# Causal masking of key-side attention scores: cleared on GpSimd after the activation, instead of added by PE mask matmuls, for pairs outside the expert spans

A Trainium2 kernel in raw Bass, reviewed for correctness before it was run.

## The reference

~~~python
import numpy as np
import jax
import jax.numpy as jnp
def _softmax(x, axis=-1):
    return jax.nn.softmax(x, axis=axis)
def _gelu(x):
    return jax.nn.gelu(x, approximate=True)
def _silu(x):
    return jax.nn.silu(x)
def _sigmoid(x):
    return jax.nn.sigmoid(x)
def _layernorm(x, axis=-1, eps=1e-05):
    m = jnp.mean(x, axis=axis, keepdims=True)
    v = jnp.var(x, axis=axis, keepdims=True)
    return (x - m) / jnp.sqrt(v + eps)
def _scatter_add(tgt, idx, src, axis=0):
    return tgt.at[idx].add(src)
def _segment_sum(src, seg, n):
    return jax.ops.segment_sum(src, seg, n)
kernel_name = 'mk_prb_d2_jaxref_r4_fd5a7d'
def setup_inputs(seed: int=0):
    np.random.seed(seed)
    _w = jnp.asarray
    def _L0_attn_setup():
        import jax, jax.numpy as jnp
        import numpy as np
        B, T, D = (2, 512, 256)
        H = 16
        HD = D // H
        DL = 128
        NR = 64
        EPS = 1.1920929e-07
        def _rms_norm(x, w):
            ms = jnp.mean(jnp.square(x), axis=-1, keepdims=True)
            return x * jax.lax.rsqrt(ms + EPS) * w
        key = jax.random.key(seed)
        ks = jax.random.split(key, 10)
        s = 0.02
        return {'x': jax.random.normal(ks[0], (B, T, D), dtype=jnp.float32), 'W_DQ': jax.random.normal(ks[1], (DL, HD), dtype=jnp.float32) * s, 'W_UQ': jax.random.normal(ks[2], (HD, DL), dtype=jnp.float32) * s, 'W_DKV': jax.random.normal(ks[3], (2 * DL, HD), dtype=jnp.float32) * s, 'W_UKV': jax.random.normal(ks[4], (2 * HD, 2 * DL), dtype=jnp.float32) * s, 'W_QR': jax.random.normal(ks[5], (NR, HD), dtype=jnp.float32) * s, 'W_KR': jax.random.normal(ks[6], (NR, HD), dtype=jnp.float32) * s, 'W_O': jax.random.normal(ks[7], (HD, HD), dtype=jnp.float32) * s, 'q_norm_w': jnp.ones((HD,), dtype=jnp.float32), 'k_norm_w': jnp.ones((HD,), dtype=jnp.float32)}
    _L0_attn_in = _L0_attn_setup()
    def _L0_ffn_setup():
        import jax, jax.numpy as jnp
        import numpy as np
        SWIGLU_ALPHA = 1.702
        SWIGLU_LIMIT = 7.0
        TOP_K = 4
        key = jax.random.key(seed)
        k = jax.random.split(key, 5)
        B, S, D, E, I = (2, 256, 256, 8, 512)
        return {'hidden_states': jax.random.normal(k[0], (B, S, D), dtype=jnp.float32), 'router_weight': jax.random.normal(k[1], (E, D), dtype=jnp.float32) * 0.02, 'router_bias': jnp.zeros((E,), dtype=jnp.float32), 'gate_up_proj': jax.random.normal(k[2], (E, 2 * I, D), dtype=jnp.float32) * 0.02, 'gate_up_proj_bias': jnp.zeros((E, 2 * I), dtype=jnp.float32), 'down_proj': jax.random.normal(k[3], (E, D, I), dtype=jnp.float32) * 0.02, 'down_proj_bias': jnp.zeros((E, D), dtype=jnp.float32)}
    _L0_ffn_in = _L0_ffn_setup()
    def _L1_attn_setup():
        import jax, jax.numpy as jnp
        import numpy as np
        B, L, D, H = (2, 512, 256, 16)
        HD = D // H
        NEG = -1000000000.0
        def sparsemax(z):
            n = z.shape[-1]
            z_sorted = jnp.flip(jnp.sort(z, axis=-1), axis=-1)
            cssv = jnp.cumsum(z_sorted, axis=-1)
            r = jnp.arange(1, n + 1, dtype=z.dtype)
            support = 1.0 + r * z_sorted > cssv
            k = jnp.sum(support, axis=-1, keepdims=True)
            cssv_k = jnp.take_along_axis(cssv, k - 1, axis=-1)
            tau = (cssv_k - 1.0) / k.astype(z.dtype)
            return jnp.maximum(z - tau, 0.0)
        key = jax.random.key(seed)
        ks = jax.random.split(key, 5)
        s = 1.0 / np.sqrt(D)
        return {'x': jax.random.normal(ks[0], (B, L, D), dtype=jnp.float32), 'Wq': jax.random.normal(ks[1], (D, D), dtype=jnp.float32) * s, 'Wk': jax.random.normal(ks[2], (D, D), dtype=jnp.float32) * s, 'Wv': jax.random.normal(ks[3], (D, D), dtype=jnp.float32) * s, 'Wo': jax.random.normal(ks[4], (D, D), dtype=jnp.float32) * s}
    _L1_attn_in = _L1_attn_setup()
    def _L1_ffn_setup():
        import jax, jax.numpy as jnp
        import numpy as np
        B, S, D = (2, 512, 256)
        H, HKV = (16, 4)
        HD = D // H
        F, E, K = (512, 8, 2)
        THETA = 10000.0
        EPS = 1e-05
        def _rmsnorm(x, w):
            return x * jax.lax.rsqrt(jnp.mean(x * x, axis=-1, keepdims=True) + EPS) * w
        def _rope_cos_sin(seq_len, head_dim, theta):
            inv_freq = 1.0 / theta ** (jnp.arange(0, head_dim, 2, dtype=jnp.float32) / head_dim)
            freqs = jnp.arange(seq_len, dtype=jnp.float32)[:, None] * inv_freq
            return (jnp.cos(freqs), jnp.sin(freqs))
        def _apply_rope(x, cos, sin):
            x1, x2 = jnp.split(x, 2, axis=-1)
            c = cos[None, :, None, :]
            s = sin[None, :, None, :]
            return jnp.concatenate([x1 * c - x2 * s, x2 * c + x1 * s], axis=-1)
        key = jax.random.key(seed)
        ks = jax.random.split(key, 12)
        s = 0.02
        return {'hidden_states': jax.random.normal(ks[0], (B, S, D), jnp.float32), 'ln1_w': 1.0 + 0.1 * jax.random.normal(ks[1], (D,), jnp.float32), 'ln2_w': 1.0 + 0.1 * jax.random.normal(ks[2], (D,), jnp.float32), 'Wq': s * jax.random.normal(ks[3], (D, H * HD), jnp.float32), 'Wk': s * jax.random.normal(ks[4], (D, HKV * HD), jnp.float32), 'Wv': s * jax.random.normal(ks[5], (D, HKV * HD), jnp.float32), 'Wo': s * jax.random.normal(ks[6], (H * HD, D), jnp.float32), 'Wr': s * jax.random.normal(ks[7], (D, E), jnp.float32), 'Wg': s * jax.random.normal(ks[8], (E, D, F), jnp.float32), 'Wu': s * jax.random.normal(ks[9], (E, D, F), jnp.float32), 'Wd': s * jax.random.normal(ks[10], (E, F, D), jnp.float32)}
    _L1_ffn_in = _L1_ffn_setup()
    _d = {'L0_attn_x': _L0_attn_in['x'], 'L0_attn_W_DQ': _L0_attn_in['W_DQ'], 'L0_attn_W_UQ': _L0_attn_in['W_UQ'], 'L0_attn_W_DKV': _L0_attn_in['W_DKV'], 'L0_attn_W_UKV': _L0_attn_in['W_UKV'], 'L0_attn_W_QR': _L0_attn_in['W_QR'], 'L0_attn_W_KR': _L0_attn_in['W_KR'], 'L0_attn_W_O': _L0_attn_in['W_O'], 'L0_attn_q_norm_w': _L0_attn_in['q_norm_w'], 'L0_attn_k_norm_w': _L0_attn_in['k_norm_w'], 'L0_ffn_router_weight': _L0_ffn_in['router_weight'], 'L0_ffn_router_bias': _L0_ffn_in['router_bias'], 'L0_ffn_gate_up_proj': _L0_ffn_in['gate_up_proj'], 'L0_ffn_gate_up_proj_bias': _L0_ffn_in['gate_up_proj_bias'], 'L0_ffn_down_proj': _L0_ffn_in['down_proj'], 'L0_ffn_down_proj_bias': _L0_ffn_in['down_proj_bias'], 'L1_attn_Wq': _L1_attn_in['Wq'], 'L1_attn_Wk': _L1_attn_in['Wk'], 'L1_attn_Wv': _L1_attn_in['Wv'], 'L1_attn_Wo': _L1_attn_in['Wo'], 'L1_ffn_ln1_w': _L1_ffn_in['ln1_w'], 'L1_ffn_ln2_w': _L1_ffn_in['ln2_w'], 'L1_ffn_Wq': _L1_ffn_in['Wq'], 'L1_ffn_Wk': _L1_ffn_in['Wk'], 'L1_ffn_Wv': _L1_ffn_in['Wv'], 'L1_ffn_Wo': _L1_ffn_in['Wo'], 'L1_ffn_Wr': _L1_ffn_in['Wr'], 'L1_ffn_Wg': _L1_ffn_in['Wg'], 'L1_ffn_Wu': _L1_ffn_in['Wu'], 'L1_ffn_Wd': _L1_ffn_in['Wd']}
    _x0 = _d['L0_attn_x']
    _d['L0_attn_x'] = jax.random.normal(jax.random.fold_in(jax.random.key(seed), 1), (8, 512, 256), dtype=_x0.dtype)
    del _x0
    return _d
def reference(L0_attn_x, L0_attn_W_DQ, L0_attn_W_UQ, L0_attn_W_DKV, L0_attn_W_UKV, L0_attn_W_QR, L0_attn_W_KR, L0_attn_W_O, L0_attn_q_norm_w, L0_attn_k_norm_w, L0_ffn_router_weight, L0_ffn_router_bias, L0_ffn_gate_up_proj, L0_ffn_gate_up_proj_bias, L0_ffn_down_proj, L0_ffn_down_proj_bias, L1_attn_Wq, L1_attn_Wk, L1_attn_Wv, L1_attn_Wo, L1_ffn_ln1_w, L1_ffn_ln2_w, L1_ffn_Wq, L1_ffn_Wk, L1_ffn_Wv, L1_ffn_Wo, L1_ffn_Wr, L1_ffn_Wg, L1_ffn_Wu, L1_ffn_Wd):
    def _L0_attn_ref(x, W_DQ, W_UQ, W_DKV, W_UKV, W_QR, W_KR, W_O, q_norm_w, k_norm_w):
        import jax, jax.numpy as jnp
        import numpy as np
        B, T, D = (2, 512, 256)
        H = 16
        HD = D // H
        DL = 128
        NR = 64
        EPS = 1.1920929e-07
        def _rms_norm(x, w):
            ms = jnp.mean(jnp.square(x), axis=-1, keepdims=True)
            return x * jax.lax.rsqrt(ms + EPS) * w
        b, t, d = x.shape
        scale = HD ** (-0.5)
        xh = x.reshape(b, t, H, HD).transpose(0, 2, 1, 3)
        c_q = jnp.einsum('bhtd,ld->bhtl', xh, W_DQ)
        q_c = jnp.einsum('bhtl,dl->bhtd', c_q, W_UQ)
        q_c_norm = _rms_norm(q_c, q_norm_w)
        q_r = jnp.einsum('bhtd,rd->bhtr', q_c_norm, W_QR)
        q = jnp.concatenate([q_c_norm, q_r], axis=-1)
        c_kv = jnp.einsum('bhtd,ld->bhtl', xh, W_DKV)
        kv = jnp.einsum('bhtl,dl->bhtd', c_kv, W_UKV)
        k_c, v_c = (kv[..., :HD], kv[..., HD:])
        k_c_norm = _rms_norm(k_c, k_norm_w)
        k_r = jnp.einsum('bhtd,rd->bhtr', xh, W_KR)
        k = jnp.concatenate([k_c_norm, k_r], axis=-1)
        scores = jnp.einsum('bhqd,bhkd->bhqk', q, k) * scale
        causal = jnp.triu(jnp.full((t, t), -jnp.inf, dtype=scores.dtype), k=1)
        attn = jax.nn.softmax(scores + causal, axis=-1)
        ctx = jnp.einsum('bhqk,bhkd->bhqd', attn, v_c)
        out = jnp.einsum('bhtd,od->bhto', ctx, W_O)
        return out.transpose(0, 2, 1, 3).reshape(b, t, d)
    def _L0_ffn_ref(hidden_states, router_weight, router_bias, gate_up_proj, gate_up_proj_bias, down_proj, down_proj_bias):
        import jax, jax.numpy as jnp
        import numpy as np
        SWIGLU_ALPHA = 1.702
        SWIGLU_LIMIT = 7.0
        TOP_K = 4
        B, S, D = hidden_states.shape
        E = router_weight.shape[0]
        x = hidden_states.reshape(-1, D)
        N = x.shape[0]
        logits = x @ router_weight.T + router_bias
        topk_logits, topk_idx = jax.lax.top_k(logits, TOP_K)
        topk_w = jax.nn.softmax(topk_logits.astype(jnp.float32), axis=-1)
        combine = jnp.zeros((N, E), dtype=jnp.float32)
        combine = combine.at[jnp.arange(N)[:, None], topk_idx].set(topk_w)
        gate_up = jnp.einsum('nd,ejd->nej', x, gate_up_proj) + gate_up_proj_bias
        gate, up = jnp.split(gate_up, 2, axis=-1)
        gate = jnp.minimum(gate, SWIGLU_LIMIT)
        up = jnp.clip(up, -SWIGLU_LIMIT, SWIGLU_LIMIT)
        act = (up + 1.0) * gate * jax.nn.sigmoid(SWIGLU_ALPHA * gate)
        out = jnp.einsum('nei,edi->ned', act, down_proj) + down_proj_bias
        y = jnp.einsum('ned,ne->nd', out, combine.astype(out.dtype))
        return y.reshape(B, S, D)
    def _L1_attn_ref(x, Wq, Wk, Wv, Wo):
        import jax, jax.numpy as jnp
        import numpy as np
        B, L, D, H = (2, 512, 256, 16)
        HD = D // H
        NEG = -1000000000.0
        def sparsemax(z):
            n = z.shape[-1]
            z_sorted = jnp.flip(jnp.sort(z, axis=-1), axis=-1)
            cssv = jnp.cumsum(z_sorted, axis=-1)
            r = jnp.arange(1, n + 1, dtype=z.dtype)
            support = 1.0 + r * z_sorted > cssv
            k = jnp.sum(support, axis=-1, keepdims=True)
            cssv_k = jnp.take_along_axis(cssv, k - 1, axis=-1)
            tau = (cssv_k - 1.0) / k.astype(z.dtype)
            return jnp.maximum(z - tau, 0.0)
        b, l, d = x.shape
        def proj(W):
            return jnp.einsum('bld,ed->ble', x, W).reshape(b, l, H, HD).transpose(0, 2, 1, 3)
        q, k, v = (proj(Wq), proj(Wk), proj(Wv))
        scores = jnp.einsum('bhqd,bhkd->bhqk', q, k) / np.sqrt(HD)
        causal = jnp.tril(jnp.ones((l, l), dtype=bool))
        scores = jnp.where(causal, scores, NEG)
        attn = sparsemax(scores)
        out = jnp.einsum('bhqk,bhkd->bhqd', attn, v)
        out = out.transpose(0, 2, 1, 3).reshape(b, l, d)
        return jnp.einsum('bld,ed->ble', out, Wo)
    def _L1_ffn_ref(hidden_states, ln1_w, ln2_w, Wq, Wk, Wv, Wo, Wr, Wg, Wu, Wd):
        import jax, jax.numpy as jnp
        import numpy as np
        B, S, D = (2, 512, 256)
        H, HKV = (16, 4)
        HD = D // H
        F, E, K = (512, 8, 2)
        THETA = 10000.0
        EPS = 1e-05
        def _rmsnorm(x, w):
            return x * jax.lax.rsqrt(jnp.mean(x * x, axis=-1, keepdims=True) + EPS) * w
        def _rope_cos_sin(seq_len, head_dim, theta):
            inv_freq = 1.0 / theta ** (jnp.arange(0, head_dim, 2, dtype=jnp.float32) / head_dim)
            freqs = jnp.arange(seq_len, dtype=jnp.float32)[:, None] * inv_freq
            return (jnp.cos(freqs), jnp.sin(freqs))
        def _apply_rope(x, cos, sin):
            x1, x2 = jnp.split(x, 2, axis=-1)
            c = cos[None, :, None, :]
            s = sin[None, :, None, :]
            return jnp.concatenate([x1 * c - x2 * s, x2 * c + x1 * s], axis=-1)
        b, s, d = hidden_states.shape
        residual = hidden_states
        h = _rmsnorm(hidden_states, ln1_w)
        q = (h @ Wq).reshape(b, s, H, HD)
        k = (h @ Wk).reshape(b, s, HKV, HD)
        v = (h @ Wv).reshape(b, s, HKV, HD)
        cos, sin = _rope_cos_sin(s, HD, THETA)
        q = _apply_rope(q, cos, sin)
        k = _apply_rope(k, cos, sin)
        rep = H // HKV
        k = jnp.repeat(k, rep, axis=2)
        v = jnp.repeat(v, rep, axis=2)
        scores = jnp.einsum('bqhd,bkhd->bhqk', q, k) / np.sqrt(HD).astype(np.float32)
        causal = jnp.tril(jnp.ones((s, s), dtype=bool))
        scores = jnp.where(causal[None, None], scores, jnp.finfo(scores.dtype).min)
        attn = jax.nn.softmax(scores, axis=-1)
        ctx = jnp.einsum('bhqk,bkhd->bqhd', attn, v).reshape(b, s, H * HD)
        attn_out = ctx @ Wo
        h = jnp.clip(residual + attn_out, -100.0, 100.0)
        residual = h
        hn = _rmsnorm(h, ln2_w)
        flat = hn.reshape(b * s, d)
        logits = flat @ Wr
        probs = jax.nn.softmax(logits, axis=-1)
        topv, topi = jax.lax.top_k(probs, K)
        topv = topv / jnp.sum(topv, axis=-1, keepdims=True)
        w = jnp.sum(jax.nn.one_hot(topi, E, dtype=flat.dtype) * topv[..., None], axis=1)
        g = jnp.einsum('td,edf->etf', flat, Wg)
        u = jnp.einsum('td,edf->etf', flat, Wu)
        a = jax.nn.silu(g) * u
        o = jnp.einsum('etf,efd->etd', a, Wd)
        moe_out = jnp.einsum('te,etd->td', w, o).reshape(b, s, d)
        out = jnp.clip(residual + moe_out, -100.0, 100.0)
        return out
    x = L0_attn_x
    xn = _layernorm(x, axis=-1)
    x = x + _L0_attn_ref(xn, L0_attn_W_DQ, L0_attn_W_UQ, L0_attn_W_DKV, L0_attn_W_UKV, L0_attn_W_QR, L0_attn_W_KR, L0_attn_W_O, L0_attn_q_norm_w, L0_attn_k_norm_w) + _L0_ffn_ref(xn, L0_ffn_router_weight, L0_ffn_router_bias, L0_ffn_gate_up_proj, L0_ffn_gate_up_proj_bias, L0_ffn_down_proj, L0_ffn_down_proj_bias)
    xn = _layernorm(x, axis=-1)
    x = x + _L1_attn_ref(xn, L1_attn_Wq, L1_attn_Wk, L1_attn_Wv, L1_attn_Wo) + _L1_ffn_ref(xn, L1_ffn_ln1_w, L1_ffn_ln2_w, L1_ffn_Wq, L1_ffn_Wk, L1_ffn_Wv, L1_ffn_Wo, L1_ffn_Wr, L1_ffn_Wg, L1_ffn_Wu, L1_ffn_Wd)
    return x
_drawn_inputs = setup_inputs
def setup_inputs(seed=0):
    import zlib
    import numpy as np
    out = dict(_drawn_inputs(seed))
    spreads = {'L0_attn_q_norm_w': (1.0, 0.6),
     'L0_attn_k_norm_w': (1.0, 0.6),
     'L0_ffn_router_bias': (0.0, 0.1),
     'L0_ffn_gate_up_proj_bias': (0.0, 0.404),
     'L0_ffn_down_proj_bias': (0.0, 0.1)}
    factors = {'L0_attn_W_DQ': 8.0,
     'L0_attn_W_UQ': 8.0,
     'L0_attn_W_DKV': 8.0,
     'L0_attn_W_UKV': 8.0,
     'L0_attn_W_QR': 8.0,
     'L0_attn_W_KR': 8.0,
     'L0_attn_W_O': 8.0,
     'L1_ffn_ln1_w': 8.0,
     'L1_ffn_ln2_w': 8.0,
     'L1_ffn_Wq': 8.0,
     'L1_ffn_Wk': 8.0,
     'L1_ffn_Wv': 8.0,
     'L1_ffn_Wo': 8.0,
     'L1_ffn_Wr': 7.968,
     'L1_ffn_Wg': 6.982,
     'L1_ffn_Wu': 6.92,
     'L1_ffn_Wd': 6.9,
     'L1_attn_Wq': 8.0,
     'L1_attn_Wk': 7.973,
     'L1_attn_Wv': 7.683,
     'L1_attn_Wo': 7.723}
    for name, (base, spread) in spreads.items():
        noise = np.random.default_rng([zlib.crc32(name.encode()), seed]).standard_normal(out[name].shape)
        drawn = base * np.exp(spread * noise) if base else spread * noise
        out[name] = jnp.asarray(drawn.astype(out[name].dtype))
    for name, factor in factors.items():
        out[name] = (out[name] * factor).astype(out[name].dtype)
    return out
~~~

## The kernel before

This version passed the check below.

Parts that the change does not touch are left out, as marked.

~~~python
from contextlib import ExitStack
import numpy as np
import concourse.bass as bass
from concourse import mybir
P = 128
F32 = mybir.dt.float32
F32R = mybir.dt.float32r
BF16 = mybir.dt.bfloat16
I32 = mybir.dt.int32
ALU = mybir.AluOpType
ACT = mybir.ActivationFunctionType
AX = mybir.AxisListType
RMAX = bass.bass_isa.ReduceOp.max
B, T, D = 8, 512, 256
H, HD = 16, 16
HKV = 4
E, F = 8, 512
NT = T // P
DC = D // P
FC = F // P
NP = H // 2
NTOK = B * T
CHOICES = (4, 2)
TS = 256
XR = D + E
BLOCKS = NTOK // TS + 1
PAD_BLOCKS = 16
ROWS = (E * BLOCKS + PAD_BLOCKS) * TS
GU, DN = DC * 2 * F, FC * D
GB = 2 * GU + 16
TABLE = 80
TILES = tuple(NTOK * k // TS + E - 1 for k in CHOICES)
FIRST_TILE = (0, TILES[0])
PIECES = (15, 6)
SPANS = tuple((a, a - -6 * t // n) for a, t, n in zip((21, 138), TILES, PIECES))
FIRST_GATHERS = 55
PARTS = (slice(0, 4), slice(4, 10), slice(10, H))
FIRST_SCATTERS = (10, 5, 5, 10, 10, 8, 10, 5, 5, 5, 5, 10, 12, 12, 12, 4)
KINDS = ["mla"] * B + ["gqa"] * B + ["spm"] * B
SCATTERS = ((), (), (0,), (1,), (2,), (3, 4), (5,), (6, 7))
SW = 64
SHIFT = 3 * HD
MASKED = -1.0e30
LN_EPS, QK_EPS, RMS_EPS = 1e-5, 1.1920929e-07, 1e-5
ALPHA, LIMIT = 1.702, 7.0
NEWTON = 21
ROOT_START = float(0x5F3759DF)
ROOTED = (1, 2, B - 1)
Q_UNITS = []
K_UNITS = []
for _j in range(2):
    Q_UNITS += [[(_j, 3, 0, 512)], [(_j, 2, 0, 384), (_j, 0, 384, 128)], [(_j, 1, 0, 256)]]
    K_UNITS += [[(_j, 0, 0, 512)], [(_j, 3, 0, 128), (_j, 1, 128, 384)], [(_j, 2, 0, 256)]]
NU = len(Q_UNITS)
PT_AT = {0: 0, 2: 512, 3: 768, 1: 896}
PT_W = 1280
class Chain:
    def __init__(self, eng, sem):
        self.eng, self.sem, self.n = eng, sem, 0
    def __call__(self, ins):
        self.n += 1
        ins.then_inc(self.sem, 1)
        self.eng.wait_ge(self.sem, self.n)
class Ring:
    def __init__(self, banks, releases, last):
        self.banks, self.releases, self.last = banks, releases, last
        self.uses, self.turn = 0, 0
        self.by = {engine: 0 for engine in releases}
        self.at, self.count, self.former, self.place = {}, {}, {}, {}
    def add(self, name, engine):
        bank = self.banks[self.turn % len(self.banks)]
        self.turn += 1
        self.uses += 1
        self.by[engine] += 1
        self.at[name], self.count[name], self.place[name] = self.uses, self.by[engine], bank
        self.former[name] = self.last.get(bank.name)
        self.last[bank.name] = (self.releases[engine], self.by[engine])
    def change(self, banks):
        self.banks, self.turn = banks, 0
    def bank(self, name):
        return self.place[name]
    def full(self, name):
        return self.at[name]
class Area:
    def __init__(self, nc, at):
        self.nc, self.at = nc, at
    def __call__(self, name, shape, dt=F32):
        size = 2 if dt == BF16 else 4
        for n in shape[1:]:
            size *= n
        made = self.nc.alloc_sbuf_tensor_at(name, shape, dt, offset=self.at)
        self.at += -(-size // 32) * 32
        return made
def bcast(ap, axis, n):
    shape = list(ap.shape)
    shape.insert(axis, n)
    return ap.unsqueeze(axis).broadcast_to(shape)
def program(nc, dram, outs):
    ctx = ExitStack()
    with ctx:
        build(nc, dram, outs, ctx)
def build(nc, dram, outs, ctx):
    def sb(name, shape, dt=F32, stack=ctx):
        if stack is not ctx:
            name = f"{name}_{nc.next_id()}"
        return stack.enter_context(nc.sbuf_tensor(name, shape, dt))
# ... lines 107 to 109 left out
    x1_dram = nc.dram_tensor("x1_scratch", [NTOK, D], F32).ap()
    z_dram = nc.dram_tensor("z_scratch", [NTOK, D], F32).ap()
    xs_dram = nc.dram_tensor("xs_scratch", [ROWS, XR], F32).ap()
    ys_dram = nc.dram_tensor("ys_scratch", [TILES[0] * TS, D], F32).ap()
    wu_dram = [nc.dram_tensor(f"wu{i}_scratch", [E, P, GB], F32).ap() for i in range(2)]
    wd_dram = [nc.dram_tensor(f"wd{i}_scratch", [E, P, 2 * DN], F32).ap() for i in range(2)]
# ... lines 116 to 119 left out
    banks = [ctx.enter_context(nc.psum_tensor(f"bank{i}", [P, 512], F32)) for i in range(8)]
# ... lines 121 to 141 left out
    V = [sb(f"V{i}", [P, NT, H, HD + 1]) for i in range(2)]
# ... lines 143 to 147 left out
    def sem_maker():
        made = []
        def new(name):
            s = nc.alloc_semaphore(f"{name}_{nc.next_id()}")
# ... lines 152 to 198 left out
    def table_scratch(make, layer):
        k = CHOICES[layer]
        return {
# ... lines 202 to 204 left out
            "past": make("past", [P, TABLE, E]),
            "which": make("which", [P, 3, TABLE]),
            "at": make("at", [P, 2, B * NT * k]),
            "beyond": make("beyond", [P, B * NT * k, E]),
            "move": make("move", [P, 2, E]),
        }
    def tabulate_on(dve, chain, scratch, empty, cleared, tabled):
        n, over, below, past = (scratch[name] for name in ("n", "over", "below", "past"))
        which = scratch["which"]
        dve.memset(empty[:, :, :], 0.0).then_inc(cleared, 1)
        dve.tensor_copy(ends[:, :], running[:, :]).then_inc(cleared, 1)
# ... lines 216 to 221 left out
        chain(dve.tensor_tensor(past[:, :, :], bcast(count[:, :], 2, E), bcast(n[:, 3, :], 1, TABLE), ALU.is_ge))
        chain(dve.tensor_reduce(which[:, 0, :], past[:, :, :], AX.X, ALU.add))
        chain(dve.tensor_tensor(past[:, :, :], past[:, :, :], bcast(n[:, 3, :], 1, TABLE), ALU.mult))
        chain(dve.reduce_max(which[:, 1, :], past[:, :, :], AX.X))
        chain(dve.tensor_tensor(which[:, 2, :], count[:, :], which[:, 1, :], ALU.subtract))
        chain(dve.scalar_tensor_tensor(which[:, 2, :], which[:, 0, :], float(BLOCKS), which[:, 2, :], ALU.mult,
                                       ALU.add))
        chain(dve.tensor_scalar(which[:, 2, :], which[:, 2, :], float(E * BLOCKS + PAD_BLOCKS - 1), None, ALU.min))
        chain(dve.tensor_scalar(which[:, 0, :], which[:, 0, :], float(E - 1), None, ALU.min))
        dve.tensor_copy(table[:, 0, :], which[:, 2, :]).then_inc(tabled, 1)
        dve.tensor_copy(table[:, 1, :], which[:, 0, :]).then_inc(tabled, 1)
    def compact_slots(dve, chain, layer, scratch, tabled):
        k = CHOICES[layer]
        own = slots[layer][:, 0:B * NT, :].rearrange("p n k -> p (n k)")
        n, at, beyond, move = (scratch[name] for name in ("n", "at", "beyond", "move"))
        chain(dve.tensor_copy(at[:, 0, :], own))
        chain(dve.scalar_tensor_tensor(move[:, 0, :], n[:, 2, :], float(TS), first[:, :], ALU.mult, ALU.subtract))
        chain(dve.tensor_copy(move[:, 1, :], move[:, 0, :]))
        chain(dve.tensor_tensor(move[:, 1, 1:E], move[:, 0, 1:E], move[:, 0, 0:E - 1], ALU.subtract))
        chain(dve.tensor_tensor(beyond[:, :, :], bcast(at[:, 0, :], 2, E), bcast(first[:, :], 1, B * NT * k), ALU.is_ge))
        chain(dve.tensor_tensor(beyond[:, :, :], beyond[:, :, :], bcast(move[:, 1, :], 1, B * NT * k), ALU.mult))
        chain(dve.tensor_reduce(at[:, 1, :], beyond[:, :, :], AX.X, ALU.add))
        chain(dve.tensor_tensor(at[:, 0, :], at[:, 0, :], at[:, 1, :], ALU.add))
        dve.tensor_copy(own, at[:, 0, :]).then_inc(tabled, 1)
        dve.tensor_copy(running[:, :], first[:, :]).then_inc(tabled, 1)
        dve.wait_ge(tabled, 4)
    def pipeline(kinds, its, mems, em=None, boot=None, general=False):
        new, done = sem_maker()
        nb = len(kinds)
        steps = nb * NP
        start = {kind: kinds.index(kind) for kind in kinds}
        rows_at = [sum(kind != "gqa" for kind in kinds[:n + 1]) for n in range(nb)]
        def loc(n):
            return n - start[kinds[n]]
        def is_at(n, kind):
            return 0 <= n < nb and kinds[n] == kind
        def key_pair(G):
            return G - G % (NP // HKV) if kinds[G // NP] == "gqa" else G
        key_pairs = sorted({key_pair(G) for G in range(steps)})
        key_at = {G: key_pairs.index(key_pair(G)) for G in range(steps)}
        plan = {}
        for layer, (a, b) in enumerate(SPANS if em else ()):
            work = []
            for s in range(FIRST_TILE[layer], FIRST_TILE[layer] + TILES[layer] + 1):
                cur, prev = s < FIRST_TILE[layer] + TILES[layer], s > FIRST_TILE[layer]
                ups = [[("gate", s, m), ("up", s, m)] if cur else [] for m in range(2)]
                downs = [[("down", s - 1, m)] if prev else [] for m in range(2)]
                if layer == 0:
                    work += ups[0] + ups[1][:1] + downs[0] + ups[1][1:] + downs[1]
                else:
                    work += ups[0] + downs[0] + ups[1] + downs[1]
            for G in range(a, b):
                own = work[PIECES[layer] * (G - a):PIECES[layer] * (G - a + 1)]
                plan[G] = [own[len(own) * q // 6:len(own) * (q + 1) // 6] for q in range(6)]
        begins, ends_at = [a for a, _ in SPANS], [b for _, b in SPANS]
        def grouped_at(n):
            return is_at(n, "gqa") or is_at(n + 1, "gqa")
        def by_power(n):
            return sum(m not in ROOTED for m in range(n + 1))
        def moments(n):
            return norms[:, loc(n), :] if kinds[n] == "mla" else stats[n % 2]
        def stats_of(n):
            return sum(m == 0 or kinds[m] != "mla" for m in range(n + 1))
        def layer_of(s):
            return int(s >= FIRST_TILE[1])
        def last_tile(s):
            return s + 1 in (FIRST_TILE[1], FIRST_TILE[1] + TILES[1])
        def tiles_to(s):
            return FIRST_TILE[layer_of(s)] + TILES[layer_of(s)]
        wide, narrow = (banks[0:4], banks[4:8]), (banks[0:2], banks[5:8])
        last = {}
        x_full, x_act, x_dve = new("x_full"), new("x_act"), new("x_dve")
        s_full, s_act, s_dve = new("s_full"), new("s_act"), new("s_dve")
        first_banks = (banks[0:2], banks[2:8]) if general else wide
        X = Ring(first_banks[0], {"act": x_act, "dve": x_dve}, last)
        S = Ring(first_banks[1], {"act": s_act, "dve": s_dve}, last)
        dve_step, pool_step, pt_ready = new("dve_step"), new("pool_step"), new("pt_ready")
        rows_in = new("rows_in")
        var_ready, std_ready, xn_ready = new("var_ready"), new("std_ready"), new("xn_ready")
        k_half, stack_ready, shift_ready = new("k_half"), new("stack_ready"), new("shift_ready")
        proj_ready = {kind: new(f"proj_{kind}") for kind in start}
        if "mla" in start:
            hs_full, hs_used = new("hs_full"), new("hs_used")
            mla_ready, qk_ms, qk_std, qk_first, mla_out = (
                new("mla_ready"), new("qk_ms"), new("qk_std"), new("qk_first"), new("mla_out"))
        if "gqa" in start:
            ms_ready, rms_ready, gqa_ready, ctx_ready, h_ready = (
                new("ms_ready"), new("rms_ready"), new("gqa_ready"), new("ctx_ready"), new("h_ready"))
            sq_ready, hms_ready, hstd_ready, hn_ready = (
                new("sq_ready"), new("hms_ready"), new("hstd_ready"), new("hn_ready"))
            sel_ready, lg_ready, exp_ready = new("sel_ready"), new("lg_ready"), new("exp_ready")
            comb_ready, w_ready, slot_ready = new("comb_ready"), new("w_ready"), new("slot_ready")
            moved, gathered = [new(f"moved{i}") for i in range(2)], [new(f"gathered{i}") for i in range(2)]
            raw_in, hi_ready, lo_ready, parts_out = new("raw_in"), new("hi_ready"), new("lo_ready"), new("parts_out")
            x1_saved = [new(f"x1_saved{i}") for i in range(3)]
        if "spm" in start:
            res_in, z_stored, w_in, wo_in = new("res_in"), new("z_stored"), new("w_in"), new("wo_in")
            flagged = new("flagged")
# ... lines 320 to 359 left out
        with block as block:
            @block.tensor
            def _(pe):
# ... lines 363 to 387 left out
                    if m == 0 and side == 0:
                        pe.wait_ge(x_dve, X.count[f"Xs{s}"])
                    claim(bank)
                    if g >= 1:
                        pe.wait_ge(used, g)
                    for h in range(2):
                        if h and m == 0 and side == 1 and not last_tile(s):
                            turn_x(s + 1)
                        terms = [(part, x, k) for part, x in ((0, em["xh"]), (0, em["xl"]), (GU // 2, em["xh"]))
                                 for k in range(DC)]
                        for n, (part, x, k) in enumerate(terms):
                            col = GU * m + part + 2 * TS * k + TS * side + P * h
                            mm = pe.matmul(bank[:, TS * h:TS * (h + 1)], gu[:, col:col + P],
                                           x[s % 2][:, TS * k:TS * (k + 1)],
                                           start=(n == 0), stop=(n == len(terms) - 1))
                    mm.then_inc(full, 1)
                def down(s, half):
                    if half == 0:
                        pe.wait_ge(dn_in[s % 2], 16 * (s // 2 + 1))
                    pe.wait_ge(al_ready, 2 * (s + 1))
                    claim(down_bank)
                    if s or half:
                        pe.wait_ge(y_used, 2 * s + half)
                    dn = em["dn"][s % 2]
                    terms = [(a, part, j) for a, part in ((em["ah"], 0), (em["ah"], DN), (em["al"], 0))
                             for j in range(FC)]
                    for n, (a, part, j) in enumerate(terms):
                        tok = TS * (j % 2) + P * half
                        mm = pe.matmul(down_bank[:, D * half:D * (half + 1)], a[s % 2][:, j // 2, tok:tok + P],
                                       dn[:, part + D * j:part + D * (j + 1)],
                                       start=(n == 0), stop=(n == len(terms) - 1))
                    mm.then_inc(y_full, 1)
                def experts(G, q, some=slice(None)):
                    for what, s, i in plan[G][q][some]:
                        if what == "gate":
                            up(s, i, 0)
                        elif what == "up":
                            up(s, i, 1)
                        else:
                            down(s, i)
                def scores(which, G, units):
                    mem = mems[kinds[G // NP]]
                    bare = which == "k" and G in plan
                    masks_last = which == "q" and len(S.banks) == len(units)
                    side = 0 if which == "q" else 1
                    def mask(u, start):
                        unit = (Q_UNITS if which == "q" else K_UNITS)[u]
                        diag = min(first + (P * blk if which == "q" else 0) for _, blk, first, _ in unit)
                        return pe.matmul(S.bank((which, G, u))[:, diag:diag + P * len(unit)], ident_bf[:, :],
                                         masks_bf[:, side, 0:len(unit), :].rearrange("p n k -> p (n k)"),
                                         start=start, stop=not start, skip_group_check=True)
                    for u in units:
                        name = (which, G, u)
                        S.add(name, "dve" if which == "q" else "act")
                        if S.former[name]:
                            pe.wait_ge(*S.former[name])
                        bank = S.bank(name)
                        unit = (Q_UNITS if which == "q" else K_UNITS)[u]
                        if not bare and not masks_last:
                            mask(u, True)
                        for n, (j, blk, first, width) in enumerate(unit):
                            begin = n == 0 and (bare or masks_last)
                            end = n == len(unit) - 1 and not masks_last
                            ks = mem["ksT"][key_at[G] % 2][j]
                            if which == "q":
                                mm = pe.matmul(bank[:, first:first + width], mem["qsT"][:, P * blk:P * (blk + 1)],
                                               ks[:, 0:width], start=begin, stop=end, skip_group_check=True)
                            else:
                                mm = pe.matmul(bank[:, first:first + width], ks[:, P * blk:P * (blk + 1)],
                                               mem["qaT"][:, T - width:T], start=begin, stop=end, skip_group_check=True)
                        if not masks_last:
                            mm.then_inc(s_full, 1)
                    if masks_last:
                        for u in units:
                            mask(u, False).then_inc(s_full, 1)
                def turn_rows(n):
                    pe.wait_ge(xn_ready, NT * (n + 1))
                    rows_from = mems[kinds[n]]["hrow" if kinds[n] == "gqa" else "xb"]
                    for c in range(DC):
                        turn(f"Tx{n}.{c}", "act", [rows_from[:, t, P * c:P * (c + 1)] for t in range(NT)])
                def project(n, t):
                    kind = kinds[n]
                    pe.wait_ge(x_act, X.count[f"Tx{n}.1"])
                    tok, w = slice(P * t, P * (t + 1)), mems[kind]["w"]
                    if kind == "mla":
                        for c, part in enumerate("ab"):
                            bank = take(f"proj{n}.{t}{part}", "act")
                            pe.matmul(bank[:, :], xT[:, c, tok], w[:, :, :].rearrange("p m o -> p (m o)"),
                                      start=True, stop=True).then_inc(x_full, 1)
                        return
                    cols = 512 if kind == "spm" else 384
                    if kind == "spm" and loc(n) == 0 and t == 0 and not general:
                        pe.wait_ge(w_in, 32)
                    bank = take(f"proj{n}.{t}a", "act")
                    for c in range(DC):
                        mm = pe.matmul(bank[:, 0:cols], xT[:, c, tok], w[:, c, 0:cols], start=(c == 0), stop=(c == 1))
                    mm.then_inc(x_full, 1)
                    if kind == "spm":
                        bank = take(f"proj{n}.{t}b", "act")
                        for c in range(DC):
                            mm = pe.matmul(bank[:, 0:D], xT[:, c, tok], w[:, c, 512:768], start=(c == 0), stop=(c == 1))
                        mm.then_inc(x_full, 1)
                def turn_q(name, G):
                    qs = mems[kinds[G // NP]]["qst"][G % 2]
                    turn(name, "act", [qs[:, t, :, :].rearrange("p j n -> p (j n)") for t in range(NT)])
                def turn_qk(G):
                    pe.wait_ge(stack_ready, G + 1)
                    turn_q(f"Tq{G}", G)
                    if key_pair(G) != G:
                        return
                    ks = mems[kinds[G // NP]]["kst"]
                    turn(f"Tk{G}", "act", [ks[:, t, :, :].rearrange("p j n -> p (j n)") for t in range(NT)])
                def shifted(G):
                    pe.wait_ge(shift_ready, G + 1)
                    turn_q(f"Ta{G}", G)
                def keys_in(G):
                    pe.wait_ge(x_act, X.count[f"Tk{G}" if key_pair(G) == G else f"Tq{G}"])
                    pe.wait_ge(k_half, key_at[G] + 1)
                def outputs(G):
                    n, p = divmod(G, NP)
                    pt = mems[kinds[n]]["pt"]
                    if G in plan:
                        pe.wait_ge(pt_ready, 4 * (1 + sorted(plan).index(G)))
                    else:
                        pe.wait_ge(s_act, S.count[("k", G, NU - 1)])
                    bank = take(f"O{G}", "act")
                    for kbs in ((0, 1), (3, 2)):
                        for j in range(2):
                            for half, kb in enumerate(kbs):
                                h = 2 * p + j
                                vh = h // (H // HKV) if kinds[n] == "gqa" else h
                                q0 = 32 * (2 * j + half)
                                mm = pe.matmul(bank[q0:q0 + HD + 1, P * kb:T], V[n % 2][:, kb, vh, :],
                                               pt[:, j, PT_AT[kb]:PT_AT[kb] + T - P * kb],
                                               start=(kb < 2), stop=(kb >= 2), skip_group_check=True)
                    mm.then_inc(x_full, 1)
                def outputs_by_rows(G):
                    pe.wait_ge(x_act, X.count[f"O{G}"])
                    oT = mems[kinds[G // NP]]["oT"]
                    turn(f"N{G}", "dve", [oT[:, P * t:P * (t + 1)] for t in range(NT)])
                def turn_context(n):
                    if kinds[n] == "spm":
                        pe.wait_ge(x_dve, X.count[f"N{NP * (n + 1) - 1}"])
                    else:
                        pe.wait_ge(ctx_ready, loc(n) + 1)
                    ctxt = mems[kinds[n]]["ctxt"][n % 2]
                    for c in range(DC):
                        turn(f"Tc{n}.{c}", "act", [ctxt[:, t, P * c:P * (c + 1)] for t in range(NT)])
                def attention_out(n):
                    mem = mems[kinds[n]]
                    pe.wait_ge(x_act, X.count[f"Tc{n}.1"])
                    if is_at(n, "spm") and loc(n) == 0 and not general:
                        pe.wait_ge(wo_in, 16)
                    for i in range(2):
                        bank = take(f"Y{n}.{i}", "dve")
                        for t in (2 * i, 2 * i + 1):
                            for c in range(DC):
                                mm = pe.matmul(bank[:, D * (t % 2):D * (t % 2 + 1)], mem["cT"][:, c, P * t:P * (t + 1)],
                                               mem["wo"][:, c, :], start=(c == 0), stop=(c == 1))
                        mm.then_inc(x_full, 1)
                def turn_hidden(n):
                    pe.wait_ge(hn_ready, NT * (loc(n) + 1))
                    xw = mems["gqa"]["xw"][n % 2]
                    for c in range(DC):
                        turn(f"Th{n}.{c}", "act", [xw[:, t, P * c:P * (c + 1)] for t in range(NT)])
# ... lines 553 to 602 left out
                def pair_with_experts(G):
                    n, p = divmod(G, NP)
                    nxt = n + 1 < nb
                    shifted(G)
                    if G and G - 1 not in plan:
                        outputs(G - 1)
                    if G:
                        outputs_by_rows(G - 1)
                    if G in begins:
                        use(narrow)
                        turn_x(FIRST_TILE[begins.index(G)])
                    experts(G, 0)
                    pe.wait_ge(x_act, X.count[f"Ta{G}"])
# ... lines 616 to 642 left out
                    if G + 1 in ends_at:
                        tiles = 2 * tiles_to(plan[G][5][-1][1])
                        last[gate_bank.name] = (g_used, tiles)
                        last[up_bank.name] = (a_ready, tiles)
                        last[down_bank.name] = (y_used, tiles)
                        use(wide)
                def pair_alone(G):
# ... lines 650 to 677 left out
                    if n + 1 < nb and p == 1 and grouped_at(n):
                        turn_rows(n + 1)
                    if G and G - 1 not in plan:
                        outputs(G - 1)
                    pe.wait_ge(x_act, X.count[f"Ta{G}"])
# ... lines 683 to 725 left out
                for G in range(steps):
                    if G in plan:
                        pair_with_experts(G)
                    else:
# ... lines 730 to 735 left out
            def _(sp):
# ... lines 737 to 786 left out
                def experts(G, q, some=slice(None)):
                    for what, s, i in plan[G][q][some]:
                        if what == "up" and i == 0 and s == FIRST_TILE[layer_of(s)]:
                            load_x(s + 2)
# ... lines 791 to 904 left out
                for G in range(steps):
                    n, p = divmod(G, NP)
                    if G in plan:
                        for q in range(6):
                            experts(G, q)
# ... lines 910 to 959 left out
            def _(pool):
# ... lines 961 to 966 left out
                def experts(G, q, some=slice(None)):
                    for what, s, i in plan[G][q][some]:
                        if what == "up":
                            low(2 * s + i)
                def stack(G):
# ... lines 972 to 1015 left out
                    pool.tensor_copy(ks[:, :, :, HD:2 * HD], ks[:, :, :, 0:HD]).then_inc(stack_ready, 1)
                def clear(G, j):
                    pt = mems[kinds[G // NP]]["pt"]
                    pool.wait_ge(s_act, S.count[("k", G, NU // 2 * (j + 1) - 1)])
                    for first, size in ((0, 1024), (768, 256)):
                        blocks = pt[:, j, first:first + size].rearrange("p (n q) -> p n q", n=2)[:, :, 0:P]
                        pool.affine_select(out=blocks, in_=blocks, pattern=[[0, 2], [1, P]], compare_op=ALU.is_ge, fill=0.0,
                                           base=0, channel_multiplier=-1).then_inc(pt_ready, 1)
                def row_std(n):
                    small = moments(n)
# ... lines 1026 to 1065 left out
                def add_outputs(b, k):
                    if b == 0 and k == 0:
                        for i in range(2):
                            pool.wait_ge(y_out[i], layer_done[1][i])
                    if b >= 4 or k:
                        pool.wait_ge(added[b % 4], 16 * NT * (CHOICES[1] * (b // 4) + k))
                    for t in range(NT):
                        at = bass.IndirectOffsetOnAxis(slots[1][:, NT * b + t, k:k + 1], 0)
                        pool.indirect_dma_start(acc[:, NT * b + t, :], None, ys_dram, at,
                                                compute_op=ALU.add).then_inc(added[b % 4], 16)
                def route_std(b):
                    small = norms[:, b, :]
                    pool.wait_ge(r_var, b)
                    pool.tensor_tensor(small[:, 4:8], small[:, 0:4], minus_half[:, 0:NT], ALU.pow).then_inc(r_std, 1)
                def route_scatter(b, t, k):
                    if t == 0 and k == 0:
                        pool.wait_ge(r_rows, NT * (b + 1))
                        pool.wait_ge(r_w, b + 1)
                        pool.wait_ge(r_slot, b + 1)
                    where = bass.IndirectOffsetOnAxis(slots[0][:, NT * b + t, k:k + 1], 0)
                    pool.indirect_dma_start(xs_dram, where, ro["rows"][b % 4][:, t, :], None).then_inc(scattered[b % 4], 16)
                def paced(G):
                    return ("q", G + 1, NU - 1), ("k", G, NU // 2 - 1), ("k", G, NU - 1)
                if boot:
                    pool.wait_ge(halves_ready, 1)
                row_std(0)
                if kinds[0] == "mla":
                    for t in range(NT):
                        first_head_rms(t, slice(0, 4), qk_first)
                    stack(0)
                    stack(1)
                    route_std(1)
                    for t in range(NT):
                        first_head_rms(t, slice(4, H), qk_std)
                else:
                    stack(0)
                    stack(1)
                for G in range(steps):
                    n, p = divmod(G, NP)
                    nxt = n + 1 < nb
                    if G in plan:
                        experts(G, 0)
                    if G + 2 < steps:
                        stack(G + 2)
                    if nxt and p == 0 and kinds[n + 1] != "mla":
                        row_std(n + 1)
                        if kinds[n + 1] == "gqa":
                            row_rms(n + 1)
                    if G in plan:
                        experts(G, 1)
                    if is_at(n + 1, "mla") and n + 1 not in ROOTED and 2 <= p <= 5:
                        head_rms(n + 1, p - 2)
                    if G in plan:
                        experts(G, 2)
                        clear(G, 0)
                        clear(G, 1)
                        for q in range(3, 6):
                            experts(G, q)
                    if routes(G, -2) and G // 2 + 1 >= 2:
                        route_std(G // 2 + 1)
                    for i, (b, t, k) in enumerate(scatter_at.get(G, ())):
                        if i % 3 == 0 and i:
                            pool.wait_ge(s_full, S.full(paced(G)[i // 3 - 1]))
                        route_scatter(b, t, k)
                    if is_at(n - 1, "gqa") and p == 3:
                        hidden_rms(n - 1)
                    if em and ends_at[0] < G <= ends_at[0] + CHOICES[0]:
                        for i in range(2):
                            gather(0, G - ends_at[0] - 1, i)
                    if em and 0 <= G - FIRST_GATHERS < NP:
                        gather(1, (G - FIRST_GATHERS) // 2, (G - FIRST_GATHERS) % 2)
                    if is_at(n, "gqa") and loc(n) + 2 < B:
                        gather(loc(n) + 2, p // 2, p % 2)
                    if is_at(n - 2, "gqa") and loc(n - 2) + 1 < B:
                        for i in SCATTERS[p]:
                            scatter(n - 2, i)
                    if is_at(n - 1, "gqa") and loc(n - 1) == B - 1 and p == NP - 1:
                        for i in range(NP):
                            scatter(n - 1, i)
                    for b, k in tail_plan.get(G, ()):
                        add_outputs(b, k)
                if em:
                    pool.wait_ge(flagged, NP * B)
                    pool.partition_all_reduce(flag_all[:, :], flag[:, :], P, RMAX).then_inc(reduced, 1)
            @block.scalar
            def _(act):
# ... lines 1152 to 1181 left out
                def experts(G, q, some=slice(None)):
                    for what, s, i in plan[G][q][some]:
                        if what == "up":
                            highs()
# ... lines 1186 to 1286 left out
                def pair_with_experts(G):
                    n, p = divmod(G, NP)
                    take_qa(G)
                    if G and G - 1 not in plan:
                        take_o(G - 1)
                    if G in begins:
                        take_x(FIRST_TILE[begins.index(G)])
                    highs()
                    experts(G, 0)
# ... lines 1296 to 1346 left out
                def pair_alone(G):
# ... lines 1348 to 1376 left out
                    if is_at(n, "gqa") and 1 <= p <= 3:
                        split_high(n, p - 1)
                    if G and G - 1 not in plan:
                        take_o(G - 1)
                    probabilities(G, range(NU))
# ... lines 1382 to 1399 left out
                for G in range(steps):
                    if G in plan:
                        pair_with_experts(G)
                    else:
# ... lines 1404 to 1407 left out
            def _(dve):
# ... lines 1409 to 1462 left out
                def experts(G, q, some=slice(None)):
                    for what, s, i in plan[G][q][some]:
                        if what == "gate":
                            finish()
# ... lines 1467 to 1841 left out
                def pair_with_experts(G):
# ... lines 1843 to 1847 left out
                    if is_at(n + 1, "mla"):
                        if p == NP - 2:
                            norm_heads(n + 1, PARTS[0])
                        if p == NP - 1:
                            norm_heads(n + 1, PARTS[1])
                    if is_at(n, "mla") and p == 1 and NP * n - 1 in plan:
                        norm_heads(n, PARTS[2])
                    if G in begins:
                        rest(FIRST_TILE[begins.index(G)])
                        pick_weight(FIRST_TILE[begins.index(G)])
                    if n + 1 < nb and p == 0 and kinds[n + 1] != "mla":
                        row_stats(n + 1)
# ... lines 1860 to 2003 left out
                for G in range(steps):
                    if G in plan:
                        pair_with_experts(G)
                    else:
# ... lines 2008 to 2168 left out
def kernel(**inputs):
# ... lines 2170 to 2186 left out
    data = {
# ... lines 2188 to 2198 left out
        "c_keep": everywhere(np.stack([np.tile(np.r_[f4(0), np.ones(7, f4)], 8), np.tile(f4(1) / np.arange(1, 9, dtype=f4), 8)])),
        "c_rope": np.ascontiguousarray(rope.reshape(NT, P, 2, HD // 2).transpose(1, 0, 2, 3)),
        "dq": np.tile(a["L0_attn_W_DQ"], (1, 8)),
        "uq": a["L0_attn_W_UQ"].T,
        "dkv": chunks(np.tile(a["L0_attn_W_DKV"], (1, 8))),
        "ukv": chunks(a["L0_attn_W_UKV"].T),
        "kr": np.tile(a["L0_attn_W_KR"], (1, 8)),
# ... lines 2206 to 2226 left out
    dram = {k[3:]: nc.dram_tensor(k, list(v.shape), mybir.dt.from_np(v.dtype), kind="ExternalInput").ap()
            for k, v in data.items()}
    outs = {"out": nc.dram_tensor("out", [NTOK, D], F32, kind="ExternalOutput").ap()}
# ... lines 2230 to 2233 left out
~~~

## The change

Pairs that share the machine with the experts already leave out the key-side mask matmuls, and GpSimd zeroes the forbidden half of the diagonal blocks of `pt` afterwards. The change extends this to the pairs between the two expert spans, listed in `CLEARED_ALONE`, to take mask matmuls off the tensor engine. `selected` joins both groups, and `pt_ready` is counted over it. For a pair without experts the clear runs at the start of the next GpSimd trip, ahead of `stack(G + 2)`.

~~~diff
--- before.py
+++ after.py
@@ -53,8 +53,9 @@
     K_UNITS += [[(_j, 0, 0, 512)], [(_j, 3, 0, 128), (_j, 1, 128, 384)], [(_j, 2, 0, 256)]]
 NU = len(Q_UNITS)
 PT_AT = {0: 0, 2: 512, 3: 768, 1: 896}
 PT_W = 1280
+CLEARED_ALONE = (range(48, 137),)
 class Chain:
     def __init__(self, eng, sem):
         self.eng, self.sem, self.n = eng, sem, 0
     def __call__(self, ins):
@@ -273,8 +274,9 @@
             for G in range(a, b):
                 own = work[PIECES[layer] * (G - a):PIECES[layer] * (G - a + 1)]
                 plan[G] = [own[len(own) * q // 6:len(own) * (q + 1) // 6] for q in range(6)]
         begins, ends_at = [a for a, _ in SPANS], [b for _, b in SPANS]
+        selected = sorted(set(plan).union(*CLEARED_ALONE)) if em else []
         def grouped_at(n):
             return is_at(n, "gqa") or is_at(n + 1, "gqa")
         def by_power(n):
             return sum(m not in ROOTED for m in range(n + 1))
@@ -426,9 +428,9 @@
                         else:
                             down(s, i)
                 def scores(which, G, units):
                     mem = mems[kinds[G // NP]]
-                    bare = which == "k" and G in plan
+                    bare = which == "k" and G in selected
                     masks_last = which == "q" and len(S.banks) == len(units)
                     side = 0 if which == "q" else 1
                     def mask(u, start):
                         unit = (Q_UNITS if which == "q" else K_UNITS)[u]
@@ -505,10 +507,10 @@
                     pe.wait_ge(k_half, key_at[G] + 1)
                 def outputs(G):
                     n, p = divmod(G, NP)
                     pt = mems[kinds[n]]["pt"]
-                    if G in plan:
-                        pe.wait_ge(pt_ready, 4 * (1 + sorted(plan).index(G)))
+                    if G in selected:
+                        pe.wait_ge(pt_ready, 4 * (1 + selected.index(G)))
                     else:
                         pe.wait_ge(s_act, S.count[("k", G, NU - 1)])
                     bank = take(f"O{G}", "act")
                     for kbs in ((0, 1), (3, 2)):
@@ -1104,8 +1106,11 @@
                     n, p = divmod(G, NP)
                     nxt = n + 1 < nb
                     if G in plan:
                         experts(G, 0)
+                    if G - 1 in selected and G - 1 not in plan:
+                        clear(G - 1, 0)
+                        clear(G - 1, 1)
                     if G + 2 < steps:
                         stack(G + 2)
                     if nxt and p == 0 and kinds[n + 1] != "mla":
                         row_std(n + 1)
~~~

## The check

The check is the build for the chip, then a run in the instruction-level simulator with its race detector on. The run must end, and the outputs must be finite and agree with the reference within bounds. The ways it can end:

A. it passes
B. a data race: two accesses to the same memory (SBUF, PSUM or DRAM) that nothing orders, a PSUM bank conflict among them
C. a semaphore race: a wait that different increments can meet, or an increment or clear that is not ordered with a wait and can change what the wait sees
D. deadlock or hang: instructions wait on each other for ever, whether the build finds the cycle, the simulator stops, or the run times out
E. NaN or inf turns up in an output or on the way
F. wrong values: finite, but they differ from the reference by more than the check allows
G. a read of memory that was never written or still holds another tile's data, or an access out of bounds
H. the build refuses the kernel: no space, an operand or instruction that the hardware rules do not allow, or a check of the builder such as low-precision accumulation
I. the chip stops the program with an error

## The review, before the run

**Which pairs change.** `SPANS` evaluates to (21, 50) and (138, 177), so `plan` holds 21..49 and 138..176. `selected` is 21..136 plus 138..176. The newly bare pairs are 50..63 (mla), 64..127 (every gqa pair) and 128..136 (spm). Bare pairs were so far exercised only in mla and spm.

**`pt_ready` counts.** `clear` makes two selects per `j`, hence four increments per pair. GpSimd clears 49 in trip 49, 50 in trip 51, and so on to 136 in trip 137, then 138 in trip 138. That is ascending order, so `4 * (1 + selected.index(G))` matches. Pair 137 is unselected on both sides and keeps its mask and its `s_act` wait. The total is 620.

**`pt` ordering.** ScalarE writes `pt` and increments `s_act`. `clear` waits for `S.count[("k", G, NU // 2 * (j + 1) - 1)]`, units 2 and 5, which end the two heads. PE waits on `pt_ready` before `outputs(G)`. ScalarE runs `take_o(G - 1)` before `probabilities(G, range(NU))`, so it cannot overwrite `pt` before PE has read it. This closes the race.

**Deadlock.** Trip G of GpSimd now waits for the activations of G-1 before `stack(G + 2)`. `paced` suggests pair G-1 needs stacks only up to G, made in trip G-2. Work late in trip G (`gather`, `scatter`, `hidden_rms`) now stands ahead of `outputs(G)` in PE pair G+1. A cycle needs such work to wait for something after that point. No shown line does, though parts of these helpers are hidden.

**PSUM.** With `bare`, the first matmul of a unit has `start=True`. In the two-block unit, the second writes columns 128..511 with `start=False`. Those bits were just cleared, so it overwrites, which agrees with the bank-wide clear in the Trainium skill's "PSUM — Partial Sum Buffer".

**Geometry.** The diagonal blocks sit at 0, 512, 768 and 896 of `pt`. The selects over (0, 1024) and (768, 256) hit exactly those. Partition is key and column is query, and `channel_multiplier=-1` keeps query >= key. This is correct for every kind that uses the same layout.

**Numerics, the place of least trust.** The mask used to reach the score before the exponential. Now forbidden scores go through it first. The shift in `qaT` comes from the masked query-side maximum, so it does not bound a forbidden key.

- mla: `q_c` and `k_c` are RMS-normalised. Scores have a standard deviation of a few units, so the exponential stays finite, as in pairs 21..49.
- spm: sparsemax is a clipped difference and has no exponential.
- gqa: `L1_ffn_ln1_w` is about 8, and `Wq` and `Wk` are 0.02 * 8 = 0.16. Each q or k component has deviation sqrt(256) * 8 * 0.16, about 20.5. A 16-term dot product divided by 4 has deviation 20.5² * 4 / 4, about 420.

For query 0 the only allowed key is 0, while 127 forbidden keys lie in the same diagonal block. Score differences have deviation near 600, and fp32 exp overflows above about 88. Many forbidden entries in early rows therefore become +inf in `pt`.

The Trainium skill's "ScalarE: Activation LUTs" describes exp as an fp32 evaluation. Nothing shown clamps its input.

`affine_select` replaces these entries with 0.0 before PE reads them. If it is a true select and transient infinities are allowed, the final result is correct. If the simulator demands finite results from every instruction, the first gqa exponential stops the run. A select done by multiplication would give NaN. No shown line closes this suspicion, and the old additive `MASKED = -1.0e30` avoided it.

**Fallback pipelines.** Without `em`, `selected` is empty and the masked path is unchanged.

Chances: A 0.36, B 0.03, C 0.01, D 0.05, E 0.49, F 0.03, G 0.01, H 0.01, I 0.01

Forecast: E

## The result

The version produced NaN or inf.

~~~text
NonfiniteError: dt.float32@bank6_set:[[512, 128], [1, 512]]_acted has 392 nonfinite elements, 0.59814453125%
~~~

## The repair

A later version passed the same check. Against the failing version:

~~~diff
--- before.py
+++ after.py
@@ -48,19 +48,19 @@
 ROOTED = (1, 2, B - 1)
 Q_UNITS = []
 K_UNITS = []
 for _j in range(2):
     Q_UNITS += [[(_j, 3, 0, 512)], [(_j, 2, 0, 384), (_j, 0, 384, 128)], [(_j, 1, 0, 256)]]
     K_UNITS += [[(_j, 0, 0, 512)], [(_j, 3, 0, 128), (_j, 1, 128, 384)], [(_j, 2, 0, 256)]]
 NU = len(Q_UNITS)
 PT_AT = {0: 0, 2: 512, 3: 768, 1: 896}
 PT_W = 1280
-CLEARED_ALONE = (range(48, 137),)
+CLEARED_ALONE = (range(50, 64), range(128, 137))
 class Chain:
     def __init__(self, eng, sem):
         self.eng, self.sem, self.n = eng, sem, 0
     def __call__(self, ins):
         self.n += 1
         ins.then_inc(self.sem, 1)
         self.eng.wait_ge(self.sem, self.n)
 class Ring:
     def __init__(self, banks, releases, last):
~~~

## Why

**The fault.** Two lines cause it together. `CLEARED_ALONE = (range(48, 137),)` puts the pairs 64 to 127 into `selected`, and `bare = which == "k" and G in selected` then drops their key-side mask matmul. `KINDS` lists eight `mla`, eight `gqa` and eight `spm` batches with `NP` = 8 pairs each, so 64 to 127 are exactly the gqa pairs.

Before the change, PE added `masks_bf` to the diagonal blocks ahead of the activation, so a forbidden score was already far below the row's shift. After it, the forbidden score reaches ScalarE as it is. Only later does `clear` replace the result with `fill=0.0`, after waiting for the `s_act` count of the last activation of that head. The zeroing cannot prevent an overflow in the exponential.

**Why gqa overflows.** `L1_ffn_ln1_w` is about 8, and `Wq` and `Wk` have deviation 0.02 * 8 = 0.16. A component of q or k has deviation 16 * 8 * 0.16, about 20.5. A 16-term product divided by 4 has deviation about 420. The query side keeps its mask, since `bare` needs `which == "k"`, so the row maximum that it yields covers allowed keys only. A forbidden key can lie hundreds above that, and fp32 exp overflows near 88.

**Reading the message.** Bank 6 belongs to the S ring in both `wide` and `narrow`. Of that ring's units only the key side goes to ScalarE: `S.add(name, "dve" if which == "q" else "act")`. A pattern of 128 by 512 is a 512-column unit, the first or second of a head; the third has 256 columns. The percentage agrees: 392 / 65536 = 0.598 %.

The number also points to the first unit, whose diagonal block is key block 0. If keys are exchangeable, row q has 127 - q forbidden keys, and each beats the maximum of the q + 1 allowed ones with chance 1 / (q + 2). The sum is about 445, and a margin of 88 takes some off. For the second unit the same estimate gives about 70. This is an estimate, and the message names neither pair nor unit.

**The repair.** The new value is `(range(50, 64), range(128, 137))`. Pairs 48 and 49 were in `plan` anyway, because `SPANS` gives 21 to 49, so starting at 50 changes nothing. The only real difference is that 64 to 127 leave `selected`. They get their mask matmul back, and `outputs` waits for `s_act` again. `selected.index(G)` renumbers the remaining pairs consistently on both sides.

That version passed with the mla pairs 50 to 63 and the spm pairs 128 to 136 still bare and still cleared in the next GpSimd trip. So dropping the mask, and the new place of `clear`, hold for those kinds on the inputs of this check; the fault lies in applying them to gqa. The repair cures it, since no gqa exponential sees an unmasked score. It gives up the saving there.

**Not settled.** The run stopped at the first non-finite activation, so it does not show whether the select would have removed every infinity and left correct outputs. It also does not show whether GpSimd's later `clear` would have held up the gqa pairs. The activation code and the making of the shift in `qaT` are not printed.

## On a chip

Harm on a chip is open. The Trainium skill's "ScalarE: Activation LUTs" says that exp overflows far positive, so infinities would plausibly stand in `pt` until `clear` has run, and PE reads `pt` only after `pt_ready`. If `affine_select` truly replaces the elements, the result would be right and only the checker objects; nothing shown says how the instruction treats an infinity.

## The review in hindsight

The review named the cause and chose the right letter. The deciding step was to ask of each kind separately whether a forbidden score is bounded: "The shift in `qaT` comes from the masked query-side maximum, so it does not bound a forbidden key." It then put numbers to gqa, about 420 for a score and near 600 for a difference, against 88. The statement "Many forbidden entries in early rows therefore become +inf in `pt`" fits the 392 elements reported.

Its clearances of mla and spm were borne out by the repair, which keeps both kinds bare and passes. The origin of the shift was inferred, as that code is not printed.

What it left open was whether the simulator objects to an infinity that is overwritten later, and it kept 0.36 on a pass for that reason. The run answered it: the check stops at the activation itself.

## What to carry to other kernels

When a mask moves from before an exponential to after it, a row maximum taken over the allowed entries alone does not bound the masked ones. Work out the spread of the unmasked scores from the input scales, separately for each kind of attention that the change reaches, and compare it with the exponent range. Activation results that are zeroed later still have to be finite when they are produced, because this simulator rejects a non-finite activation result on the spot. That the same shortcut passed for other layers says nothing about a layer with larger scores.
